# A change to a kernel

A Trainium2 kernel in raw Bass. Each change is traced through the code before it is run; then its result is given, and at the end why.

## The inputs

From the reference program:

~~~python
kernel_name = 'mk_gnn_preln_d4_gnn_r32_7e534f'
~~~

The reference program's inputs, by name, type and shape:

~~~text
x: float32 [3125, 128]
src: int32 [50000]
dst: int32 [50000]
edge_attr_32: float32 [50000, 32]
edge_attr_64: float32 [50000, 64]
edge_type_5: int32 [50000]
node_type_3: int32 [3125]
L0_gnn_We: float32 [3, 64, 128]
L0_gnn_be: float32 [3, 128]
L0_gnn_W1: float32 [3, 128, 128]
L0_gnn_b1: float32 [3, 128]
L0_gnn_W2: float32 [3, 128, 128]
L0_gnn_b2: float32 [3, 128]
L0_gnn_gamma: float32 [3, 128]
L0_gnn_beta: float32 [3, 128]
L1_gnn_WQ: float32 [5, 128, 128]
L1_gnn_WK: float32 [5, 128, 128]
L1_gnn_WV: float32 [5, 128, 128]
L1_gnn_a_vec: float32 [256]
L2_gnn_W_Q: float32 [3, 8, 16, 16]
L2_gnn_W_K: float32 [3, 8, 16, 16]
L2_gnn_W_V: float32 [3, 8, 16, 16]
L2_gnn_W_edge: float32 [5, 8, 16, 16]
L2_gnn_mu: float32 [8, 5]
L2_gnn_W_out: float32 [128, 128]
L2_gnn_b_out: float32 [128]
L2_gnn_ln1_g: float32 [128]
L2_gnn_ln1_b: float32 [128]
L2_gnn_W1: float32 [128, 512]
L2_gnn_b1: float32 [512]
L2_gnn_W2: float32 [512, 128]
L2_gnn_b2: float32 [128]
L2_gnn_ln2_g: float32 [128]
L2_gnn_ln2_b: float32 [128]
L3_gnn_W1: float32 [128, 288]
L3_gnn_b1: float32 [128]
L3_gnn_W2: float32 [128, 128]
L3_gnn_b2: float32 [128]
L3_gnn_Wu: float32 [128, 128]
L3_gnn_bu: float32 [128]
L3_gnn_gamma: float32 [128]
L3_gnn_beta: float32 [128]
~~~

## The kernel

This version passes the check below. Parts that the changes do not touch are left out, as marked.

~~~python
from contextlib import ExitStack
import numpy as np
import concourse.bass as bass
from concourse import mybir
F32 = mybir.dt.float32
I32 = mybir.dt.int32
BF16 = mybir.dt.bfloat16
U8 = mybir.dt.uint8
ALU = mybir.AluOpType
ACT = mybir.ActivationFunctionType
DVE, PE = mybir.EngineType.DVE, mybir.EngineType.PE
AX = mybir.AxisListType.X
P = 128
N, E, D = 3125, 50000, 128
NBLK = (N + P - 1) // P
NPAD = NBLK * P
LASTROWS = N - (NBLK - 1) * P
EA, EB = 64, 32
NREL, NTYPE, NHEAD = 5, 3, 8
HD = D // NHEAD
FF = 4 * D
EP, EC = 125, 400
B = 4
NT = -(-((E + NBLK * (P - 1)) // P) // (2 * B)) * 2 * B
NB = NT // B
# ... lines 26 to 41 left out
GRP = (NBLK + 3) // 4
NA = 18
# ... lines 44 to 46 left out
def build(nc, a, out):
    ctx = ExitStack()
    with ctx:
# ... lines 50 to 63 left out
        tab3 = dram("table_msg", [NPAD, D])
        ident = sb("ident", [P, P])
        iota_n = sb("iota_n", [P, P])
        ones = sb("ones", [P, P])
        tri = sb("tri", [P, P])
# ... lines 69 to 73 left out
        score = sb("score", [P, NT * NHEAD])
        X = sb("X", [P, NBLK, D])
        HA = sb("HA", [P, NBLK * (D + W2N)])
        H, AG = HA[:, 0:NPAD].rearrange("p (b d) -> p b d", b=NBLK), HA[:, NPAD:NBLK * (D + W2N)]
# ... lines 78 to 89 left out
        oh = sb("oh", [P, 4, B, P])
# ... lines 91 to 93 left out
        ear = sb("ear", [P, 2, B * P])
        small = sb("small", [P, 4, 64])
        small2 = sb("small2", [P, 4, 64])
        small3 = sb("small3", [P, 4, 64])
        small4 = sb("small4", [P, 4, 64])
        gm = sb("gm", [P, 4, B, 10])
        rz = sb("rz", [B * NHEAD, 4, P])
        sf = sb("sf", [B * NHEAD, 2, P])
        stat = sb("stat", [P, 4, 32])
        lnst = sb("lnst", [P, NBLK, 6])
        pcol = sb("pcol", [P, 2])
        wt = sb("wt", [P, 1300])
        bc = sb("bc", [P, 4, D])
        col = sb("col", [P, 16])
        b2row = sb("b2row", [1, D])
        ps = ctx.enter_context(nc.psum_tensor("ps", [P, 8, 512], F32))
        aren = arena[:, :]
        T = [aren[:, i * NPAD:(i + 1) * NPAD] for i in range(5)]
# ... lines 112 to 114 left out
        pn_full, pn_free = sem("node_psum_full"), sem("node_psum_free")
        ln_var, ln_std = sem("variance_ready"), sem("deviation_ready")
        w_in = sem("weights_in")
        t_out = sem("table_out")
# ... lines 119 to 123 left out
        rank_sem, trs_sem = sem("places_chain"), sem("tr_score_chain")
        bn_done = sem("feature_statistics")
# ... lines 126 to 132 stand in the diff
        rel_in = [sem(f"rel_values_in{h}") for h in range(4)]
        rel_out = [sem(f"rel_values_out{h}") for h in range(4)]
# ... lines 135 to 138 left out
        weight_set, vt_ps = sem("att_weight_set"), sem("value_rows_in_psum")
# ... lines 140 to 149 stand in the diff
            def to(self, stage):
                upto = STAGES.index(stage) + 1
                assert upto > self.n, stage
                while self.n < upto:
                    self.n += 1
                    self.eng.drain()
                    self.eng.sem_inc(joined, 1)
                    self.eng.wait_ge(joined, 5 * self.n)
# ... lines 158 to 201 left out
        def run(eng, stages, of=0, head=0):
            deep = max(lag for lag, _ in stages)
            lead = max(head, -(-deep // 4) + 1)
            def turn(r, s):
                parts = [body(t) for lag, body in stages for t in [Batch(r, s, of).back(lag)] if t.real()]
                parts = [part for part in parts if part is not None]
                while parts:
                    parts = [part for part in parts if next(part, "ended") != "ended"]
# ... lines 210 to 244 left out
        qp = Sems("mp", "onehot", "onehotT", "node", "added", "relu", "sums", "acc", gath=True, ea=True)
# ... lines 246 to 255 left out
        fin = sem("result_out")
# ... lines 257 to 277 left out
        agg3 = AG[:, 0:NBLK * (D + 1)].rearrange("p (b w) -> p b w", b=NBLK)
# ... lines 279 to 303 left out
        psf = ps[:, :, :].rearrange("p b c -> p (b c)")
        relsum = psf[:, 0:NPAD].rearrange("p (b d) -> p b d", b=NBLK)
        T3 = [t.rearrange("p (b d) -> p b d", b=NBLK) for t in T]
# ... lines 307 to 316 left out
        flat_ring, flat_msg = (v[:, :, :, :].rearrange("p a b d -> p (a b d)") for v in (ring, msg))
# ... lines 318 to 320 left out
        NP = [T[3 + i // 2][:, i % 2 * (NPAD // 2):(i % 2 + 1) * (NPAD // 2)].bitcast(BF16).rearrange("p (b d) -> p b d", b=NBLK) for i in range(3)]
        n_rest = T3[4][:, NBLK - 4:NBLK, :]
        NED = T[2][0:GT, 0:NG4 * (P + 1)].rearrange("p (g s) -> p g s", g=NG4)
        RSD = T[2][0:GT, 1024:1024 + NG4 * P].rearrange("p (g s) -> p g s", g=NG4)
        kwb = aren[:, NPAD + 1024:NPAD + 1024 + 8 * NREL * D].rearrange("p (s j c) -> p s j c", s=2, j=4)
# ... lines 326 to 332 stand in the diff
        sum_at = 0
        hid_at, out_at, back_at, xt_at = ([GRP + l * (2 * NG + 2 * GRP) + o for l in range(3)] for o in (0, NG, 2 * NG, 2 * NG + GRP))
        hid_done, scaled_act, xt_done = ([GRP + l * (NG + NA + GRP) + o for l in range(3)] for o in (0, NG, NG + NA))
        FULL0, FREE0 = xt_at[2] + GRP, xt_done[2]
# ... lines 337 to 344 left out
        def group_blocks(z):
            return range(4 * z, min(NBLK, 4 * z + 4))
# ... lines 347 to 350 left out
        def table_counts():
            full, free, made = {}, {}, {}
            f, a, d = FULL0, hs_act + NA, hs_dve + NBLK - NA
            for i in range(GRP + 2):
# ... lines 355 to 363 left out
                if i >= 2:
                    for b in group_blocks(i - 2):
                        f, a = f + 1, a + 1
                        full["e", b], free["e", b] = f, a
                    f, d = f + 1, d + 1
# ... lines 369 to 374 stand in the diff
                eng.wait_ge(cent, hs_dve + n - NA)
        def out_block(b):
            return ps[:, b // 4, b % 4 * D:b % 4 * D + D]
        def turned_group(z):
            return slice(z * 512, min(NPAD, z * 512 + 512)), min(512, NPAD - z * 512)
        HID_BANK, OUT_BANK = (7, 0, 1, 2), (3, 4, 5, 6)
        def blocks_scaled(eng, n, l):
            eng.wait_ge(pn_free, scaled_act[l] + min(n, NA))
# ... lines 383 to 386 left out
        def per_feature(v):
            return v.unsqueeze(1).to_broadcast([P, NBLK, D])
        block = ctx.enter_context(nc.Block())
        @block.sync
        def _(sp):
            join = Join(sp)
            w = [0]
            def load(dst, src, **how):
                w[0] += 16
                sp.dma_start(dst, src, **how).then_inc(w_in, 16)
            def landed():
                sp.wait_ge(w_in, w[0])
            def rowbc(q, src):
                load(bc[:, q, :], src.rearrange("(a d) -> a d", a=1).to_broadcast([P, D]))
            def column(j, src):
                load(col[:, j:j + 1], src.rearrange("(d a) -> d a", a=1))
            def table(tab, src, n):
                sp.dma_start(tab.rearrange("(b p) d -> p b d", p=P), src).then_inc(t_out, 16)
                sp.wait_ge(t_out, 16 * n)
# ... lines 406 to 499 left out
            sp.wait_ge(dve_made, gm_set)
            for h in range(NHEAD):
                s = slice(h * HD, (h + 1) * HD)
                load(WQV[s, :, h * HD:(h + 1) * HD], a["L2_gnn_W_Q"][:, h].rearrange("t d f -> d t f"))
                load(WQV[s, :, D + h * HD:D + (h + 1) * HD], a["L2_gnn_W_V"][:, h].rearrange("t d f -> d t f"))
                load(WKb[s, :, s], a["L2_gnn_W_K"][:, h].rearrange("t d f -> d t f"))
            for h in range(NHEAD):
                s = slice(h * HD, (h + 1) * HD)
# ... lines 508 to 513 stand in the diff
            t2b = tab2.rearrange("(b p r) (w d) -> b p r w d", p=P, r=NREL, w=2)
            for z in range(GRP + 1):
                if z < GRP:
                    for b in group_blocks(z):
                        sp.wait_ge(pn_free, free["qv", b // 2])
                        sp.dma_start(t2b[b][:, :, 1, :], T3[4][:, b, :].unsqueeze(1).to_broadcast([P, NREL, D])).then_inc(t_out, 16)
                if z:
                    for b in group_blocks(z - 1):
                        sp.wait_ge(pn_free, free["e", b])
                        sp.wait_ge(cent, made["e4", z - 1])
                        sp.dma_start(t2b[b][:, :, 0, :], kwb[:, (z - 1) % 2, b % 4, :].rearrange("p (r d) -> p r d", r=NREL)).then_inc(keys_out[(z - 1) % 2], 16)
            sp.wait_ge(keys_out[0], 16 * 13)
# ... lines 526 to 531 stand in the diff
                sp.dma_start(rz[:, k % 4], resets[k * B:(k + 1) * B].rearrange("t h s -> (t h) s")).then_inc(resets_in[k % 4], 16)
            for k in range(4):
                resets_of(k)
            for k in range(NB):
# ... lines 536 to 542 left out
            join.to("tr_zero")
            for k in range(NB):
                sp.wait_ge(values_out[k % 4], 16 * (k // 4 + 1))
# ... lines 546 to 591 stand in the diff
            pool.memset(ones[:, :], 1.0).then_inc(cst, 1)
            pool.iota(idx5[:, 0:NT], pattern=[[1, NT]], base=0, channel_multiplier=0).then_inc(cst, 1)
            pool.memset(ident[:, :], 0.0).then_inc(cst, 1)
            pool.memset(T[2][:, 0:2 * SC * REC], 0.0).then_inc(cst, 1)
            pool.iota(slotr[:, :, :], pattern=[[SC * P, 2], [P, SC]], base=NT * P, channel_multiplier=1).then_inc(cst, 1)
            pool.memset(tri[:, :], 1.0).then_inc(cst, 1)
            pool.memset(fillb, 0.0).then_inc(cst2, 1)
            pool.wait_ge(cst2, 1)
            pool.memset(fillb[:, :, EA + EB + 1:EA + EB + 2], -1.0).then_inc(cst2, 1)
# ... lines 601 to 644 left out
            for k in range(NB):
# ... lines 646 to 648 left out
                for j in range(B):
# ... lines 650 to 658 stand in the diff
            ch = Chain(dve, dve_ch)
            V = nc.vector
            norms = [0]
            def tt(o, x, y, op):
                return V.tensor_tensor(o, x, y, op)
            def norm(src, dst, relu=False, gb=False):
                for _ in norm_parts(src, dst, relu, gb):
                    pass
            def norm_parts(src, dst, relu=False, gb=False):
# ... lines 668 to 671 left out
                mean, var, gap = (stat[:, q, 0:NBLK] for q in (0, 1, 2))
# ... lines 673 to 870 left out
            def feature_sums():
                dve.wait_ge(bn_done, NBLK * (norms[0] + 1))
                m0, v0, m1, v1 = (lnst[:, :, c] for c in (1, 2, 4, 5))
                mean, var, gap = (stat[:, q, 0:NBLK] for q in (0, 1, 2))
                ch(tt(mean, m0, m1, ALU.add))
                ch(tt(gap, m0, m1, ALU.subtract))
                ch(tt(var, v0, v1, ALU.add))
                ch(tt(gap, gap, gap, ALU.mult))
                ch(V.scalar_tensor_tensor(var, gap, D / 4, var, ALU.mult, ALU.add))
                ch(V.tensor_scalar(var, var, 1.0 / D, LN_EPS, ALU.mult, ALU.add))
                norms[0] += 1
                dve.sem_inc(ln_var, 1)
                ch(V.tensor_scalar(mean, mean, 0.5, None, ALU.mult))
            def inverse_deviation():
                dve.wait_ge(ln_std, norms[0])
                ch(V.reciprocal(stat[:, 3, 0:NBLK], stat[:, 2, 0:NBLK]))
                dve.sem_inc(rstd_set, 1)
# ... lines 888 to 954 left out
            def split(parts, src, rest):
                ch(V.tensor_copy(parts[0], src))
                ch(tt(rest, src, parts[0], ALU.subtract))
                ch(V.tensor_copy(parts[1], rest))
                ch(tt(parts[2], rest, parts[1], ALU.subtract))
# ... lines 960 to 1109 left out
            for z in range(GRP):
                at, n = turned_group(z)
                dve.wait_ge(pn_free, FREE0 + z + 1)
                V.scalar_tensor_tensor(Xf[:, at], ps[:, z, 0:n], 0.0, Xf[:, at], ALU.max, ALU.add).then_inc(cent, 1)
            for z in range(GRP + 1):
                if z < GRP:
                    at, n = turned_group(z)
# ... lines 1117 to 1131 left out
            for i in range(GRP + 2):
                if i < GRP:
                    at, n = turned_group(i)
# ... lines 1135 to 1137 left out
                    for t in range(NTYPE):
                        V.scalar_tensor_tensor(MXT[:, i % 2, t, 0:n], TROW[:, at], float(t), ps[:, i % 2, 0:n], ALU.is_equal, ALU.mult).then_inc(cent, 1)
                z = i - 2
                if z >= 0:
                    b0, nz = 4 * z, len(group_blocks(z))
                    dve.wait_ge(pn_free, free["qv", group_units(z)[-1]])
                    split([v[:, b0:b0 + nz, :] for v in QB], Qn[:, b0:b0 + nz, :], q_rest[:, 0:nz, :])
                    dve.wait_ge(pn_full, full["e4", z])
                    if z >= 2:
# ... lines 1147 to 1152 stand in the diff
                dve.wait_ge(resets_in[t.s4], t.u * 16 + 16)
                if t.late(2):
                    dve.wait_ge(qm["back"], t.n - 1)
                V.tensor_tensor_scan(sf[:, t.h, :], rz[:, t.s4, :], ps[0:B * NHEAD, 4 + t.h, 0:P], 0.0, ALU.add, ALU.max).then_inc(qm["scanned"], 1)
            def end_onehots(t):
                if t.late(4):
                    dve.wait_ge(qm["sums"], t.n - 3)
                tt(oh[:, t.s4], iota_n[:, :].unsqueeze(1).to_broadcast([P, B, P]),
                   dl_end[:, bass.ds(t.k * B, B)].unsqueeze(2).to_broadcast([P, B, P]), ALU.is_equal).then_inc(qm["onehot"], 1)
# ... lines 1162 to 1183 left out
            def acc_pair(q, agg, w):
                def body(t):
                    dve.wait_ge(q["sums"], t.n + 1)
# ... lines 1187 to 1192 stand in the diff
                s = small3[:, t.s4, 0:B * NHEAD]
# ... lines 1194 to 1196 left out
                dve.wait_ge(qm["node"], t.k + 1)
# ... lines 1198 to 1218 left out
            def tr_logit(t):
# ... lines 1220 to 1232 left out
                dve.sem_inc(qt["logits"], 1)
            def tr_message(t):
                dve.wait_ge(qt["exp"], t.n + 1)
                dve.wait_ge(values_in[t.s4], t.u * 16 + 16)
                tt(msg[:, t.s4, :, 0:D].rearrange("p j (g d) -> p j g d", g=NHEAD),
# ... lines 1238 to 1278 stand in the diff
                if t.late(2):
                    dve.wait_ge(qp["node"], t.n - 1)
                V.tensor_scalar(oN[:, t.h], nrow[:, t.h], iota_p, None, ALU.is_equal).then_inc(qp["onehotT"], 1)
            def mp_add(t):
                dve.wait_ge(qp.gath[t.s4], t.u * (16 * B) + 16 * B)
                dve.wait_ge(qp["node"], t.n + 1)
                if t.late(2):
                    dve.wait_ge(qp["relu"], t.n - 1)
# ... lines 1287 to 1297 stand in the diff
            A = nc.scalar
            pn = [0]
            norms = [0]
            def evac(dst, func, bias=0.0, n=1, width=None):
                act.wait_ge(pn_full, FULL1 + pn[0] + 1)
                src = ps[:, 2 * (pn[0] % 2), 0:width]
                A.activation(dst, src, func, bias=bias).then_inc(pn_free, 1)
                pn[0] += 1
            def turned(dst):
                for g in range((NBLK + 3) // 4):
                    n = min(4, NBLK - 4 * g) * P
                    evac(dst[:, g * 512:g * 512 + n], ACT.Copy, width=n)
                act.wait_ge(pn_free, FREE1 + pn[0])
            def product(dst, func, bias):
                for g in range(NG):
                    evac(dst[:, g * G:(g + 1) * G], func, bias, width=G)
                act.wait_ge(pn_free, FREE1 + pn[0])
            def root():
                norms[0] += 1
                act.wait_ge(ln_var, norms[0])
                A.activation(stat[:, 2, 0:NBLK], stat[:, 1, 0:NBLK], ACT.Sqrt).then_inc(ln_std, 1)
# ... lines 1319 to 1323 left out
            def relu(q):
# ... lines 1325 to 1481 left out
            def tr_exp(t):
# ... lines 1483 to 1485 left out
                A.activation(msg[:, t.s4, :, D:W2N], small3[:, t.s4, 0:B * NHEAD].rearrange("p (j g) -> p j g", j=B), ACT.Exp).then_inc(qt["exp"], 1)
            def tr_rows_in(t):
                if t.late(4):
                    act.wait_ge(qt["onehotT"], t.n - 3)
# ... lines 1490 to 1544 stand in the diff
            M = nc.tensor
            pn = [0]
            def group():
                if pn[0] >= 2:
                    pe.wait_ge(pn_free, FREE1 + pn[0] - 1)
                pn[0] += 1
                return 2 * ((pn[0] - 1) % 2)
            def turn(src, cols=None):
                for g in range((NBLK + 3) // 4):
                    s = group()
                    for j in range(min(4, NBLK - 4 * g)):
                        o = ps[:, s, j * P:(j + 1) * P] if cols is None else ps[0:1, s, j * P:(j + 1) * P]
                        ins = M.transpose(o, src(4 * g + j), ident[:, :])
                    ins.then_inc(pn_full, 1)
            def turn_all(t):
                turn(lambda b: t[:, b, :])
            def product(*terms):
                for g in range(NG):
                    s = group()
                    for n, (w, x) in enumerate(terms):
                        ins = M.matmul(ps[:, s, 0:G], w, x[:, g * G:(g + 1) * G], start=(n == 0), stop=(n == len(terms) - 1))
                    ins.then_inc(pn_full, 1)
            def turned_back(t):
                turn(lambda b: t[:, b * P:(b + 1) * P])
# ... lines 1569 to 1893 left out
            run(pe, [(6, tr_into), (3, tr_lookups)])
# ... lines 1895 to 1932 stand in the diff
                if t.late(2):
                    pe.wait_ge(qp["added"], t.n - 1)
# ... lines 1935 to 1956 stand in the diff
        "L2_gnn_W_Q", "L2_gnn_W_K", "L2_gnn_W_V", "L2_gnn_W_edge", "L2_gnn_mu", "L2_gnn_W_out", "L2_gnn_b_out",
        "L2_gnn_ln1_g", "L2_gnn_ln1_b", "L2_gnn_W1", "L2_gnn_b1", "L2_gnn_W2", "L2_gnn_b2", "L2_gnn_ln2_g", "L2_gnn_ln2_b",
        "L3_gnn_b1", "L3_gnn_b2", "L3_gnn_bu", "L3_gnn_gamma", "L3_gnn_beta"]
_TURNED = {"WKT": ("L1_gnn_WK", (0, 2, 1)), "WQT": ("L1_gnn_WQ", (0, 2, 1)), "W3T": ("L3_gnn_W1", (1, 0)),
# ... lines 1961 to 1976 left out
~~~

## The check

Each version is built for the chip and then run in the instruction-level simulator with its race detector on. The run must end, and the outputs must be finite and agree with the reference within bounds. A version can fail by a data race, a semaphore race, a deadlock, NaN or inf, wrong values, a read of memory that it has not written, or a refusal by the build. The simulator fills memory that was never written with NaN and refuses most reads of bytes that still belong to an earlier tile.

## Change 1, to the kernel above

~~~diff
--- before.py
+++ after.py
@@ -126,7 +126,7 @@
         outs_set, cent, rstd_set = sem("layer_out_set"), sem("node_rows_set"), sem("inverse_deviation_set")
         resets_in = [sem(f"reset_rows_in{h}") for h in range(4)]
         dve_made, pe_made, act_made = sem("dve_made"), sem("pe_made"), sem("act_made")
-        (x_padded, h_ready, slot_fields, ends_set, ends_taken, relv_set, kq_set, sc_set, seg_in, seg_set, gm_set, comb_in, mr_set, node_parts) = range(1, 15)
+        (x_padded, h_ready, slot_fields, ends_set, ends_taken, relv_set, kq_set, sc_set, seg_in, seg_set, gm_set, comb_in, mr_set, mw_cleared, kron_cleared, node_parts) = range(1, 17)
         (rows_turned, ends_turned, relv_ps, kq_ps, sc_turned, seg_back, rel_sums, tr_sums) = range(1, 9)
         (dst_rows, src_rows, key_rows, ends_copied, seg_exp, comb_exp) = range(1, 7)
         rowsd_out = sem("slot_rows_out")
@@ -140,10 +140,7 @@
         nt_ps, nt_free = sem("node_terms_in_psum"), sem("node_terms_taken")
         STAGES = (["slots", "records"]
                   + ["rel_vectors", "tr_values"]
-                  + ["tr_zero", "trB", "tr_mean", "tr_meanT", "tr_mixT", "tr_mix", "tr_norm1", "tr_norm1T",
-                     "tr_hiddenT", "tr_ffT", "tr_ff", "tr_out"]
-                  + ["mp_weights", "mp_T", "mp_node", "mp_table", "mp", "mp_sumT", "mp_msgT", "mp_updT", "mp_upd",
-                     "mp_out"])
+                  + ["tr_zero"])
         class Join:
             def __init__(self, eng):
                 self.eng, self.n = eng, 0
@@ -326,7 +323,16 @@
         kvring = aren[:, NPAD:NPAD + 4 * B * 2 * D].rearrange("p (s j w) -> p s j w", s=4, j=B)
         MXP = T[3][:, 0:NBLK * 3 * NHEAD // 2].bitcast(BF16).rearrange("p (b i g) -> p b i g", b=NBLK, i=3)
         mx_rest = T[3][:, 2 * NPAD // 4:2 * NPAD // 4 + NBLK * NHEAD].rearrange("p (b g) -> p b g", b=NBLK)
-        densum = psf[:, NPAD:NPAD + NBLK * NHEAD].rearrange("p (b g) -> p b g", b=NBLK)
+        Hf = HA[:, 0:NPAD]
+        W_out, W_1, W_2 = wt[:, 0:D], wt[:, D:D + FF], wt[:, D + FF:D + 2 * FF]
+        bout_row, ln2b_row = wt[:, D + 2 * FF:2 * D + 2 * FF], tri[:, :]
+        MW = T[4][:, 1600:1600 + 5 * D]
+        mp_rows = T[4][:, 1600 + 5 * D:1600 + 8 * D].rearrange("p (q d) -> p q d", q=3)
+        W_c = MW[:, 3 * D:4 * D]
+        W2m, b2c, b2wide = flat_msg[:, 0:D], flat_msg[0:NBLK, D:2 * D], small2[:, 3, 0:NBLK]
+        KR = score[0:33, 0:NPAD]
+        DG = gm[:, :, :, :].rearrange("p a b c -> p (a b c)")[0:33, 0:P]
+        hidden = [v[:, 0:2048].rearrange("p (c n) -> p c n", c=4) for v in (oh[:, :, :, :].rearrange("p a b d -> p (a b d)"), flat_ring)]
         in_w = {}
         def layer(l):
             return 3 * D * (l % 2), 2 * (l % 2), 2 * (l % 2)
@@ -369,6 +375,64 @@
                     full["e4", i - 2], made["e4", i - 2] = f, d
             return full, free, made, f, a, d
         full, free, made, FULL1, FREE1, DVE1 = table_counts()
+        def tail_counts():
+            full, free, made = {}, {}, {}
+            f, a, d = FULL1, FREE1, DVE1
+            for i in range(GRP + 1):
+                if i < GRP:
+                    f, a, d = f + 1, a + 1, d + 1
+                    full["mean", i], free["mean", i], made["mean", i] = f, a, d
+                if i:
+                    f += 1
+                    full["mix", i - 1] = f
+            full["w2"], free["w2"], full["wc"], free["wc"] = f + 1, a + 1, f + 2, a + 2
+            f, a = f + 2, a + 2
+            free["s1"], made["mixed"], made["c1"], made["s1"] = a, d, d + GRP, d + GRP + NBLK
+            a, d = a + NA, d + GRP + 2 * NBLK - NA
+            made["h"], made["y"] = d, d + GRP
+            d += 2 * GRP
+            for i in range(GRP + 2):
+                if i < GRP:
+                    f, a = f + 1, a + 1
+                    full["ht", i], free["ht", i] = f, a
+                if 0 <= i - 1 < GRP:
+                    for c in range(4):
+                        f, a = f + 1, a + 1
+                        full["hid", i - 1, c], free["hid", i - 1, c] = f, a
+                if i >= 2:
+                    f += 1
+                    full["ff", i - 2] = f
+            free["s2"], made["c2"], made["x2"], made["c3"], made["s3"] = a, d, d + NBLK, d + NBLK + GRP, d + 2 * NBLK + GRP
+            a, d = a + NBLK, d + 3 * NBLK + GRP - NA
+            free["s3"], made["node"] = a, d
+            a, d = a + NA, d + GRP
+            for i in range(GRP + 1):
+                if i < GRP:
+                    f, a = f + 1, a + 1
+                    full["xt", i], free["xt", i] = f, a
+                if i:
+                    f, a = f + 2, a + 1
+                    full["tab", i - 1], free["tab", i - 1], full["node", i - 1] = f - 1, a, f
+            f, a = f + 1, a + 1
+            full["deg"], free["deg"] = f, a
+            for i in range(GRP + 1):
+                if i < GRP:
+                    f, a = f + 1, a + 1
+                    full["at", i], free["at", i] = f, a
+                if i:
+                    f += 1
+                    full["upd", i - 1] = f
+            free["s4"], made["upd"], made["c4"], made["out"] = a, d, d + GRP, d + GRP + NBLK
+            return full, free, made
+        tfull, tfree, tmade = tail_counts()
+        def mean_bank(z):
+            return 7 if z == 0 else z - 1
+        def by_group(z, buf):
+            return buf[:, 4 * z:4 * z + len(group_blocks(z)), :]
+        def scaled_upto(eng, n, which):
+            eng.wait_ge(pn_free, tfree[which] + min(n, NA))
+            if n > NA:
+                eng.wait_ge(cent, tmade[which] + n - NA)
         def h_scaled(eng, n):
             eng.wait_ge(pn_free, hs_act + min(n, NA))
             if n > NA:
@@ -508,6 +572,8 @@
                 load(WEb[s, :, s], a["L2_gnn_W_edge"][:, h].rearrange("t d f -> d t f"))
             load(muv, a["L2_gnn_mu"].rearrange("h r -> (h r)").rearrange("(a c) -> a c", a=1).to_broadcast([P, NHEAD * NREL]))
             sp.wait_ge(dve_made, mr_set)
+            load(bout_row, a["L2_gnn_b_out"].rearrange("(a d) -> a d", a=1).to_broadcast([P, D]))
+            load(ln2b_row, a["L2_gnn_ln2_b"].rearrange("(a d) -> a d", a=1).to_broadcast([P, D]))
             load(types, a["node_type_3"].rearrange("(a n) -> a n", a=1).to_broadcast([P, N]))
             in_w["tr"] = w[0]
             landed()
@@ -526,6 +592,24 @@
             sp.wait_ge(keys_out[1], 16 * 12)
             sp.wait_ge(t_out, 16 * (7 + NBLK))
             join.to("tr_values")
+            load(W_out, a["L2_gnn_W_out"])
+            load(W_1, a["L2_gnn_W1"])
+            load(W_2.rearrange("p (c n) -> p c n", c=4), a["L2_gnn_W2"].rearrange("(c p) n -> p c n", p=P))
+            for c in range(4):
+                column(1 + c, a["L2_gnn_b1"][c * P:(c + 1) * P])
+            column(5, a["L2_gnn_ln1_b"])
+            column(6, a["L3_gnn_b2"])
+            for q, v in enumerate((a["L2_gnn_ln1_g"], a["L2_gnn_ln1_b"], a["L2_gnn_b2"], a["L2_gnn_ln2_g"])):
+                rowbc(q, v)
+            load(MW[:, D:2 * D], a["W3T"][0:D, :])
+            load(MW[:, 2 * D:3 * D], a["W3T"][D:2 * D, :])
+            load(MW[:, 3 * D:4 * D], a["W32T"])
+            load(MW[:, 4 * D:5 * D], a["WuT"])
+            for q, v in enumerate((a["L3_gnn_gamma"], a["L3_gnn_beta"], a["L3_gnn_b1"])):
+                load(mp_rows[:, q, :], v.rearrange("(a d) -> a d", a=1).to_broadcast([P, D]))
+            sp.wait_ge(dve_made, mw_cleared)
+            load(MW[0:EB, 0:D], a["W3T"][2 * D:2 * D + EB, :])
+            in_w["tail"] = w[0]
             def resets_of(k):
                 if k >= 4:
                     sp.wait_ge(qm["scanned"], k - 3)
@@ -546,46 +630,26 @@
                 if k >= 4:
                     sp.wait_ge(qt["messages"], k - 3)
                 sp.dma_start(ring[:, k % 4, :, 0:D], vals[k].rearrange("p (j d) -> p j d", j=B)).then_inc(values_in[k % 4], 16)
-            join.to("trB")
-            load(wt[:, 0:D], a["L2_gnn_W_out"])
-            load(wt[:, D:D + FF], a["L2_gnn_W1"])
-            load(wt[:, D + FF:D + 2 * FF].rearrange("p (c n) -> p c n", c=4), a["L2_gnn_W2"].rearrange("(c p) n -> p c n", p=P))
-            column(0, a["L2_gnn_b_out"])
-            for c in range(4):
-                column(1 + c, a["L2_gnn_b1"][c * P:(c + 1) * P])
-            column(5, a["L2_gnn_b2"])
-            rowbc(0, a["L2_gnn_ln1_g"])
-            rowbc(1, a["L2_gnn_ln1_b"])
             landed()
-            join.to("tr_norm1")
-            rowbc(0, a["L2_gnn_ln2_g"])
-            rowbc(1, a["L2_gnn_ln2_b"])
-            landed()
-            join.to("tr_out")
-            load(wt[0:EB, 0:D], a["W3T"][2 * D:2 * D + EB, :])
-            load(wt[:, D:2 * D], a["W3T"][0:D, :])
-            load(wt[:, 2 * D:3 * D], a["W3T"][D:2 * D, :])
-            load(wt[:, 3 * D:4 * D], a["W32T"])
-            load(wt[:, 4 * D:5 * D], a["WuT"])
-            column(0, a["L3_gnn_bu"])
-            load(b2row[:, :], a["L3_gnn_b2"].rearrange("(a d) -> a d", a=1))
-            rowbc(0, a["L3_gnn_gamma"])
-            rowbc(1, a["L3_gnn_beta"])
-            rowbc(2, a["L3_gnn_b1"])
-            landed()
-            join.to("mp_node")
-            table(tab3, T3[1], 8 + NBLK)
-            join.to("mp_table")
+            sp.wait_ge(dve_made, kron_cleared)
+            load(KR[32:33, :].rearrange("p (b d) -> p b d", b=NBLK), a["L3_gnn_bu"].rearrange("(a c d) -> a c d", a=1, c=1).to_broadcast([1, NBLK, D]))
+            in_w["kron"] = w[0]
+            t3v = tab3.rearrange("(b p) d -> p b d", p=P)
+            for z in range(GRP):
+                sp.wait_ge(pn_free, tfree["tab", z])
+                sp.dma_start(by_group(z, t3v), by_group(z, T3[0])).then_inc(t_out, 16)
             def attrs3(t):
                 if t.late(2):
                     sp.wait_ge(qp["node"], t.n - 1)
                 sp.dma_start(ear[0:EB, t.h, :], eat[bass.ds(t.k, 1), EA:EAB, :].rearrange("a p c -> p (a c)")).then_inc(qp.ea[t.h], 16)
             run(sp, [(0, attrs3)])
-            join.to("mp_out")
             ov = out[0:(NBLK - 1) * P, :].rearrange("(b p) d -> p b d", p=P)
-            sp.dma_start(ov, X[:, 0:NBLK - 1, :]).then_inc(fin, 16)
+            for z0, z1 in ((0, 3), (3, 5), (5, 6)):
+                sp.wait_ge(cent, tmade["out"] + z1)
+                sp.dma_start(ov[:, 4 * z0:4 * z1, :], X[:, 4 * z0:4 * z1, :]).then_inc(fin, 16)
+            sp.wait_ge(cent, tmade["out"] + GRP)
             sp.dma_start(out[(NBLK - 1) * P:N, :], X[0:LASTROWS, NBLK - 1, :]).then_inc(fin, 16)
-            sp.wait_ge(fin, 32)
+            sp.wait_ge(fin, 64)
         @block.gpsimd
         def _(pool):
             join = Join(pool)
@@ -650,9 +714,8 @@
                     pool.indirect_dma_start(
                         out=kvring[:, k % 4, j, :], out_offset=None, in_=tab2[:, :],
                         in_offset=bass.IndirectOffsetOnAxis(ap=idx5[:, k * B + j:k * B + j + 1], axis=0)).then_inc(qm.gath[k % 4], 16)
-            join.to("mp_table")
+            pool.wait_ge(t_out, 16 * (7 + NBLK + GRP))
             gathers(qp, "added", tab3, D, idx1)
-            join.to("mp_out")
         @block.vector
         def _(dve):
             join = Join(dve)
@@ -1147,6 +1210,8 @@
                         dve.wait_ge(keys_out[z % 2], 16 * 4 * (z // 2))
                     V.tensor_copy(kwb[:, z % 2, 0:nz, 4 * D:], ps[:, 7, 0:nz * D].rearrange("p (j d) -> p j d", j=nz)).then_inc(cent, 1)
             dve.wait_ge(cent, DVE1)
+            ch(tt(H[:, :, :], H[:, :, :], per_feature(bout_row), ALU.add))
+            ch(tt(X[:, :, :], X[:, :, :], per_feature(ln2b_row), ALU.add))
             ch_acc = Steps(dve, qm["ch_acc"], 2)
             def scan_max(t):
                 dve.wait_ge(qm["rows"], t.n + 1)
@@ -1187,6 +1252,8 @@
                     yield from accumulate(q, t, into(agg, w), lambda j: ps[:, 4 + 2 * t.h + j // 2, (j % 2) * 256:(j % 2) * 256 + w])
                 return body
             join.to("tr_values")
+            ch(V.memset(MW[:, 0:D], 0.0))
+            dve.sem_inc(dve_made, 1)
             ch_tr = Steps(dve, trs_sem, 3)
             def tr_score(t):
                 ch_tr.start(t.k)
@@ -1238,41 +1305,82 @@
                    ring[:, t.s4, :, 0:D].rearrange("p j (g d) -> p j g d", g=NHEAD),
                    msg[:, t.s4, :, D:W2N].unsqueeze(3).to_broadcast([P, B, NHEAD, HD]), ALU.mult).then_inc(qt["messages"], 1)
             run(dve, [(5, tr_message), (4, onehots(qt["onehot"], qt["sums"], oh)), (3, tr_logit), (2, tr_dst_onehots)])
+            dve.wait_ge(w_in, in_w["tail"])
+            ch(V.tensor_scalar(b2wide, ones[:, 0:NBLK], col[:, 6:7], None, ALU.mult))
+            ch(tt(bc[:, 2, :], bc[:, 2, :], bc[:, 1, :], ALU.add))
             dve.wait_ge(pe_made, tr_sums)
-            den = densum
-            rden = T[4][:, 0:NBLK * NHEAD].rearrange("p (b g) -> p b g", b=NBLK)
-            ch(V.tensor_scalar(rden, den, 1e-10, None, ALU.add))
+            rden = T[4][:, 0:NBLK * NHEAD]
+            ch(V.tensor_scalar(rden, psf[:, NPAD:NPAD + NBLK * NHEAD], 1e-10, None, ALU.add))
             ch(V.reciprocal(rden, rden))
-            for g in range(NHEAD):
-                s = slice(g * HD, (g + 1) * HD)
-                ch(tt(T3[0][:, :, s], relsum[:, :, s], rden[:, :, g:g + 1].to_broadcast([P, NBLK, HD]), ALU.mult))
-            join.to("trB")
-            join.to("tr_mix")
-            ch(tt(T3[2], T3[3], H[:, :, :], ALU.add))
-            norm(T3[2], T3[0], gb=True)
-            join.to("tr_norm1")
-            join.to("tr_ff")
-            ch(tt(T3[3], T3[3], T3[0], ALU.add))
-            norm(T3[3], T3[1], gb=True)
-            ch(tt(X[:, :, :], X[:, :, :], T3[1], ALU.add))
-            norm(X[:, :, :], H[:, :, :], relu=True)
+            for z in range(GRP):
+                at, n = turned_group(z)
+                h0, nh = 4 * z * NHEAD, len(group_blocks(z)) * NHEAD
+                tt(T[2][:, at].rearrange("p (g d) -> p g d", d=HD), ps[:, z, 0:n].rearrange("p (g d) -> p g d", d=HD),
+                   rden[:, h0:h0 + nh].unsqueeze(2).to_broadcast([P, nh, HD]), ALU.mult).then_inc(cent, 1)
+            def rows_plus(which, ready, at_count, dst, src, bank):
+                for z in range(GRP + 1):
+                    if z < GRP:
+                        at, n = turned_group(z)
+                        dve.wait_ge(pn_full, tfull[ready, z])
+                        which(dst[:, at], src[:, at], ps[:, bank(z), 0:n]).then_inc(cent, 1)
+                    if z:
+                        dve.wait_ge(cent, at_count + z)
+                        for b in group_blocks(z - 1):
+                            V.bn_stats(lnst[:, b, :], dst[:, b * D:(b + 1) * D]).then_inc(bn_done, 1)
+                feature_sums()
+            def centre(src, gamma):
+                for b in range(NBLK):
+                    V.scalar_tensor_tensor(T3[0][:, b, :], src[:, b, :], stat[:, 0, b:b + 1], gamma, ALU.subtract, ALU.mult).then_inc(cent, 1)
+                    if b == 5:
+                        inverse_deviation()
+            def plus(o, x, y):
+                return tt(o, x, y, ALU.add)
+            rows_plus(plus, "mix", tmade["mixed"], T[3], Hf, mean_bank)
+            centre(T3[3], bc[:, 0, :])
+            for b in range(NA, NBLK):
+                dve.wait_ge(cent, tmade["c1"] + b + 1)
+                V.tensor_scalar(T3[0][:, b, :], T3[0][:, b, :], stat[:, 3, b:b + 1], None, ALU.mult).then_inc(cent, 1)
+            for z in range(GRP):
+                scaled_upto(dve, min(NBLK, 4 * z + 4), "s1")
+                n = len(group_blocks(z))
+                tt(by_group(z, T3[2]), by_group(z, T3[0]), bc[:, 2, :].unsqueeze(1).to_broadcast([P, n, D]), ALU.add).then_inc(cent, 1)
+            ch(V.memset(KR, 0.0))
+            dve.sem_inc(dve_made, 1)
+            dve.wait_ge(pn_free, tfree["wc"])
+            ch(tt(KR[0:NBLK, :].rearrange("p (b d) -> p b d", b=NBLK), ident[0:NBLK, 0:NBLK].unsqueeze(2).to_broadcast([NBLK, NBLK, D]),
+                  b2c.unsqueeze(1).to_broadcast([NBLK, NBLK, D]), ALU.mult))
+            ch(V.memset(DG, 1.0))
+            ch(V.memset(ear[:, :, :], 0.0))
             ch(V.memset(AG[:, :], 0.0))
             ch(V.memset(msg[:, :, :, D:D + 1], 1.0))
-            ch(V.memset(wt[:, 0:D], 0.0))
-            ch(V.memset(ear[:, :, :], 0.0))
-            join.to("tr_out")
-            join.to("mp_T")
-            for g in range((NBLK + 3) // 4):
-                n = min(4, NBLK - 4 * g)
-                dve.wait_ge(nt_ps, g + 1)
-                tt(T3[2][:, 4 * g:4 * g + n, :], ps[:, 4 + g % 2, 0:n * P].rearrange("p (b d) -> p b d", b=n),
-                   bc[:, 2, :].unsqueeze(1).to_broadcast([P, n, D]), ALU.add).then_inc(nt_free, 1)
-            dve.wait_ge(nt_free, (NBLK + 3) // 4)
-            join.to("mp_table")
-            for b0 in range(0, NBLK, 4):
-                n = min(4, NBLK - b0)
-                split([v[:, b0:b0 + n, :] for v in NP], T3[2][:, b0:b0 + n, :], n_rest[:, 0:n, :])
+            rows_plus(plus, "ff", tmade["y"], T[3], T[2], lambda z: 6 + z % 2)
+            centre(T3[3], bc[:, 3, :])
+            for z in range(GRP + 1):
+                if z < GRP:
+                    dve.wait_ge(pn_free, tfree["s2"] + min(NBLK, 4 * z + 4))
+                    tt(by_group(z, X), by_group(z, X), by_group(z, T3[0]), ALU.add).then_inc(cent, 1)
+                if z:
+                    dve.wait_ge(cent, tmade["x2"] + z)
+                    for b in group_blocks(z - 1):
+                        V.bn_stats(lnst[:, b, :], X[:, b, :]).then_inc(bn_done, 1)
+            feature_sums()
+            for b in range(NBLK):
+                V.tensor_scalar(H[:, b, :], X[:, b, :], stat[:, 0, b:b + 1], 0.0, ALU.subtract, ALU.max).then_inc(cent, 1)
+                if b == 5:
+                    inverse_deviation()
+            for b in range(NA, NBLK):
+                dve.wait_ge(cent, tmade["c3"] + b + 1)
+                V.tensor_scalar(H[:, b, :], H[:, b, :], stat[:, 3, b:b + 1], None, ALU.mult).then_inc(cent, 1)
+            for z in range(GRP):
+                at, n = turned_group(z)
+                nz = len(group_blocks(z))
+                dve.wait_ge(pn_full, tfull["node", z])
+                tt(by_group(z, T3[2]), ps[:, 4 + z % 2, 0:n].rearrange("p (b d) -> p b d", b=nz),
+                   mp_rows[:, 2, :].unsqueeze(1).to_broadcast([P, nz, D]), ALU.add).then_inc(cent, 1)
+                dve.wait_ge(cent, tmade["node"] + z + 1)
+                split([by_group(z, v) for v in NP], by_group(z, T3[2]), n_rest[:, 0:nz, :])
             dve.sem_inc(dve_made, 1)
+            ch(tt(X[:, :, :], X[:, :, :], per_feature(mp_rows[:, 1, :]), ALU.add))
             def mp_dst_onehots(t):
                 t3 = Batch(t.r, t.s, 3)
                 dve.wait_ge(drin[t.s4], t3.u * 16 + 16)
@@ -1287,11 +1395,13 @@
                 tt(mraw[:, t.h], ps[:, 2 + t.h, :].rearrange("p (j d) -> p j d", j=B), ring[:, t.s4, :, 0:D], ALU.add).then_inc(qp["added"], 1)
             run(dve, [(5, acc_pair(qp, agg3, D + 1)), (3, mp_add), (1, mp_dst_onehots), (1, onehots(qp["onehot"], qp["sums"], oh))])
             dve.wait_ge(qp["acc"], NB * B)
-            join.to("mp_upd")
-            ch(tt(T3[3], T3[2], H[:, :, :], ALU.add))
-            norm(T3[3], T3[0], gb=True)
-            ch(tt(X[:, :, :], X[:, :, :], T3[0], ALU.add))
-            join.to("mp_out")
+            def relu_plus(o, x, y):
+                return V.scalar_tensor_tensor(o, y, 0.0, x, ALU.max, ALU.add)
+            rows_plus(relu_plus, "upd", tmade["upd"], T[3], Hf, lambda z: 2 + z % 2)
+            centre(T3[3], mp_rows[:, 0, :])
+            for z in range(GRP):
+                dve.wait_ge(pn_free, tfree["s4"] + min(NBLK, 4 * z + 4))
+                tt(by_group(z, X), by_group(z, X), by_group(z, T3[0]), ALU.add).then_inc(cent, 1)
         @block.scalar
         def _(act):
             join = Join(act)
@@ -1490,55 +1600,57 @@
                 act.dma_start(drow[:, t.s4], slotrow[1:2, bass.ds(t.k * B, B), :].rearrange("w t s -> w (t s)")
                               .to_broadcast([P, B * P])).then_inc(drin[t.s4], 16)
             run(act, [(0, tr_rows_in), (4, tr_exp)])
-            join.to("tr_mean")
-            turned(T[1])
-            join.to("tr_meanT")
-            product(T[2], ACT.Identity, col[:, 0:1])
-            join.to("tr_mixT")
-            turned(T[3])
-            join.to("tr_mix")
-            root()
-            join.to("tr_norm1")
-            turned(T[1])
-            join.to("tr_norm1T")
-            hid = [T[2], T[3], T[4], AG[:, 0:NPAD]]
-            for c in range(4):
-                product(hid[c], ACT.Gelu, col[:, 1 + c:2 + c])
-            join.to("tr_hiddenT")
-            product(T[1], ACT.Identity, col[:, 5:6])
-            join.to("tr_ffT")
-            turned(T[3])
-            join.to("tr_ff")
-            root()
-            root()
-            join.to("mp_weights")
-            turned(T[0])
-            join.to("mp_T")
-            turned(T[1])
-            join.to("mp_table")
+            act.wait_ge(w_in, in_w["tail"])
+            for z in range(GRP):
+                at, n = turned_group(z)
+                act.wait_ge(pn_full, tfull["mean", z])
+                A.activation(T[1][:, at], ps[:, mean_bank(z), 0:n], ACT.Copy).then_inc(pn_free, 1)
+            act.wait_ge(pn_full, tfull["w2"])
+            A.activation(W2m, ps[:, 6, 0:D], ACT.Copy).then_inc(pn_free, 1)
+            act.wait_ge(pn_full, tfull["wc"])
+            A.activation(W_c, ps[:, 6, D:2 * D], ACT.Copy)
+            A.activation(b2c, ps[0:NBLK, 6, 2 * D:3 * D], ACT.Copy).then_inc(pn_free, 1)
+            def scale(buf, count, upto):
+                root()
+                act.wait_ge(rstd_set, norms[0] - 1)
+                for b in range(upto):
+                    act.wait_ge(cent, count + b + 1)
+                    A.activation(buf[:, b, :], buf[:, b, :], ACT.Copy, scale=stat[:, 3, b:b + 1]).then_inc(pn_free, 1)
+            scale(T3[0], tmade["c1"], NA)
+            for i in range(GRP + 1):
+                if i < GRP:
+                    at, n = turned_group(i)
+                    act.wait_ge(pn_full, tfull["ht", i])
+                    A.activation(T[1][:, at], ps[:, i % 2, 0:n], ACT.Identity, bias=col[:, 5:6]).then_inc(pn_free, 1)
+                if i:
+                    at, n = turned_group(i - 1)
+                    for c in range(4):
+                        act.wait_ge(pn_full, tfull["hid", i - 1, c])
+                        A.activation(hidden[(i - 1) % 2][:, c, 0:n], ps[:, 2 + c, 0:n], ACT.Gelu, bias=col[:, 1 + c:2 + c]).then_inc(pn_free, 1)
+            scale(T3[0], tmade["c2"], NBLK)
+            scale(H, tmade["c3"], NA)
+            for i in range(GRP + 1):
+                if i < GRP:
+                    at, n = turned_group(i)
+                    act.wait_ge(pn_full, tfull["xt", i])
+                    A.activation(T[1][:, at], ps[:, i % 2, 0:n], ACT.Copy).then_inc(pn_free, 1)
+                if i:
+                    at, n = turned_group(i - 1)
+                    act.wait_ge(pn_full, tfull["tab", i - 1])
+                    A.activation(T[0][:, at], ps[:, 2 + (i - 1) % 2, 0:n], ACT.Copy).then_inc(pn_free, 1)
             def mp_rows_in(t):
                 if t.late(2):
                     act.wait_ge(qp["onehotT"], t.n - 1)
                 act.dma_start(nrow[:, t.h], slotrow[1:2, bass.ds(t.k * B, B), :].rearrange("w t s -> w (t s)")
                               .to_broadcast([P, B * P])).then_inc(drin[t.s4], 16)
             run(act, [(0, mp_rows_in), (4, relu(qp))])
-            join.to("mp")
-            turned(T[3])
-            for g in range((NBLK + 3) // 4):
-                n = min(4, NBLK - 4 * g) * P
-                act.wait_ge(pn_full, FULL1 + pn[0] + 1)
-                A.activation(T[4][0:1, g * 512:g * 512 + n], ps[0:1, 2 * (pn[0] % 2), 0:n], ACT.Copy).then_inc(pn_free, 1)
-                pn[0] += 1
-            act.wait_ge(pn_free, FREE1 + pn[0])
-            join.to("mp_sumT")
-            product(T[0], ACT.Copy, 0.0)
-            join.to("mp_msgT")
-            product(T[1], ACT.Relu, col[:, 0:1])
-            join.to("mp_updT")
-            turned(T[2])
-            join.to("mp_upd")
-            root()
-            join.to("mp_out")
+            act.wait_ge(pn_full, tfull["deg"])
+            A.activation(DG[0:NBLK, :], ps[0:NBLK, 7, 0:P], ACT.Copy).then_inc(pn_free, 1)
+            for z in range(GRP):
+                at, n = turned_group(z)
+                act.wait_ge(pn_full, tfull["at", z])
+                A.activation(T[1][:, at], ps[:, z % 2, 0:n], ACT.Copy).then_inc(pn_free, 1)
+            scale(T3[0], tmade["c4"], NBLK)
         @block.tensor
         def _(pe):
             join = Join(pe)
@@ -1895,38 +2007,68 @@
             for z in range(7):
                 ins = M.matmul(ps[:, z, :], zero_b, any_b, start=False, stop=True)
             ins.then_inc(pe_made, 1)
-            join.to("tr_mean")
-            turn_all(T3[0])
-            join.to("tr_meanT")
-            product((wt[:, 0:D], T[1]))
-            join.to("tr_mixT")
-            turned_back(T[2])
-            join.to("tr_norm1")
-            turn_all(T3[0])
-            join.to("tr_norm1T")
-            for c in range(4):
-                product((wt[:, D + c * D:D + (c + 1) * D], T[1]))
-            join.to("tr_hiddenT")
-            hid = [T[2], T[3], T[4], AG[:, 0:NPAD]]
-            product(*[(wt[:, D + FF + c * D:D + FF + (c + 1) * D], hid[c]) for c in range(4)])
-            join.to("tr_ffT")
-            turned_back(T[1])
-            join.to("mp_weights")
-            turn_all(H)
-            join.to("mp_T")
-            for g in range((NBLK + 3) // 4):
-                s, n = group(), min(4, NBLK - 4 * g)
-                for j in range(n):
-                    hb = T[0][:, (4 * g + j) * P:(4 * g + j + 1) * P]
-                    ins = M.matmul(ps[:, s, j * P:(j + 1) * P], hb, wt[:, D:2 * D], start=True, stop=True)
-                ins.then_inc(pn_full, 1)
-                if g >= 2:
-                    pe.wait_ge(nt_free, g - 1)
-                for j in range(n):
-                    hb = T[0][:, (4 * g + j) * P:(4 * g + j + 1) * P]
-                    ins = M.matmul(ps[:, 4 + g % 2, j * P:(j + 1) * P], hb, wt[:, 2 * D:3 * D], start=True, stop=True)
-                ins.then_inc(nt_ps, 1)
-            join.to("mp_table")
+            pe.wait_ge(w_in, in_w["tail"])
+            for i in range(GRP + 1):
+                if i < GRP:
+                    pe.wait_ge(cent, tmade["mean", i])
+                    for b in group_blocks(i):
+                        ins = M.transpose(ps[:, mean_bank(i), (b % 4) * P:(b % 4) * P + P], T3[2][:, b, :], ident[:, :])
+                    ins.then_inc(pn_full, 1)
+                if i:
+                    z = i - 1
+                    pe.wait_ge(pn_free, tfree["mean", z])
+                    for b in group_blocks(z):
+                        ins = M.matmul(ps[:, mean_bank(z), (b % 4) * D:(b % 4) * D + D], T[1][:, b * P:(b + 1) * P], W_out, start=True, stop=True)
+                    ins.then_inc(pn_full, 1)
+            M.transpose(ps[:, 6, 0:D], MW[:, 3 * D:4 * D], ident[:, :]).then_inc(pn_full, 1)
+            pe.wait_ge(pn_free, tfree["w2"])
+            M.matmul(ps[:, 6, D:2 * D], W2m, MW[:, 4 * D:5 * D], start=True, stop=True)
+            M.matmul(ps[0:NBLK, 6, 2 * D:3 * D], b2wide, MW[:, 4 * D:5 * D], start=True, stop=True).then_inc(pn_full, 1)
+            for i in range(GRP + 2):
+                if i < GRP:
+                    scaled_upto(pe, min(NBLK, 4 * i + 4), "s1")
+                    if i >= 2:
+                        pe.wait_ge(pn_free, tfree["ht", i - 2])
+                    for b in group_blocks(i):
+                        ins = M.transpose(ps[:, i % 2, (b % 4) * P:(b % 4) * P + P], T3[0][:, b, :], ident[:, :])
+                    ins.then_inc(pn_full, 1)
+                z = i - 1
+                if 0 <= z < GRP:
+                    at, n = turned_group(z)
+                    pe.wait_ge(pn_free, tfree["ht", z])
+                    for c in range(4):
+                        if z:
+                            pe.wait_ge(pn_free, tfree["hid", z - 1, c])
+                        M.matmul(ps[:, 2 + c, 0:n], W_1[:, c * D:(c + 1) * D], T[1][:, at], start=True, stop=True).then_inc(pn_full, 1)
+                z = i - 2
+                if z >= 0:
+                    pe.wait_ge(pn_free, tfree["hid", z, 3])
+                    if z >= 2:
+                        pe.wait_ge(cent, tmade["y"] + z - 1)
+                    for b in group_blocks(z):
+                        o = (b % 4) * D
+                        for c in range(4):
+                            ins = M.matmul(ps[:, 6 + z % 2, o:o + D], hidden[z % 2][:, c, o:o + P], W_2[:, c * D:(c + 1) * D],
+                                           start=(c == 0), stop=(c == 3))
+                    ins.then_inc(pn_full, 1)
+            for i in range(GRP + 1):
+                if i < GRP:
+                    scaled_upto(pe, min(NBLK, 4 * i + 4), "s3")
+                    if i >= 2:
+                        pe.wait_ge(pn_free, tfree["xt", i - 2])
+                    for b in group_blocks(i):
+                        ins = M.transpose(ps[:, i % 2, (b % 4) * P:(b % 4) * P + P], H[:, b, :], ident[:, :])
+                    ins.then_inc(pn_full, 1)
+                if i:
+                    z = i - 1
+                    pe.wait_ge(pn_free, tfree["xt", z])
+                    if z >= 2:
+                        pe.wait_ge(pn_free, tfree["tab", z - 2])
+                        pe.wait_ge(cent, tmade["node"] + z - 1)
+                    for w, bank in ((1, 2 + z % 2), (2, 4 + z % 2)):
+                        for b in group_blocks(z):
+                            ins = M.matmul(ps[:, bank, (b % 4) * D:(b % 4) * D + D], T[1][:, b * P:(b + 1) * P], MW[:, w * D:(w + 1) * D], start=True, stop=True)
+                        ins.then_inc(pn_full, 1)
             def nd_mp(t):
                 pe.wait_ge(qp["onehotT"], t.n + 1)
                 pe.wait_ge(qp.ea[t.h], t.i * 16 + 16)
@@ -1935,22 +2077,32 @@
                 blocks = blocks_of(pe, PE, t)
                 for j in range(B):
                     o = ps[:, 2 + t.h, j * P:(j + 1) * P]
-                    M.matmul(o, ear[:, t.h, j * P:(j + 1) * P], wt[:, 0:D], start=True, stop=False)
+                    M.matmul(o, ear[:, t.h, j * P:(j + 1) * P], MW[:, 0:D], start=True, stop=False)
                     for i in range(3):
                         ins = M.matmul(o, oN[:, t.h, j * P:(j + 1) * P], rows_at(NP[i], D)(blocks[j]), start=False, stop=(i == 2))
                 ins.then_inc(qp["node"], 1)
             pe.wait_ge(dve_made, node_parts)
             run(pe, [(4, sums(qp, D + 1, pair(D + 1))), (2, nd_mp)])
-            join.to("mp")
-            turn(lambda b: agg3[:, b, 0:D])
-            turn(lambda b: agg3[:, b, D:D + 1], cols=1)
-            join.to("mp_sumT")
-            product((wt[:, 3 * D:4 * D], T[3]), (b2row[0:1, :], T[4][0:1]))
-            join.to("mp_msgT")
-            product((wt[:, 4 * D:5 * D], T[0]))
-            join.to("mp_updT")
-            turned_back(T[1])
-            join.to("mp_out")
+            pe.wait_ge(qp["acc"], NB * B)
+            pe.wait_ge(w_in, in_w["kron"])
+            M.transpose(ps[0:NBLK, 7, 0:P], agg3[:, :, D], ident[:, :]).then_inc(pn_full, 1)
+            for i in range(GRP + 1):
+                if i < GRP:
+                    if i >= 2:
+                        pe.wait_ge(pn_free, tfree["at", i - 2])
+                    for b in group_blocks(i):
+                        ins = M.transpose(ps[:, i % 2, (b % 4) * P:(b % 4) * P + P], agg3[:, b, 0:D], ident[:, :])
+                    ins.then_inc(pn_full, 1)
+                if i:
+                    z = i - 1
+                    pe.wait_ge(pn_free, tfree["at", z])
+                    if z >= 2:
+                        pe.wait_ge(cent, tmade["upd"] + z - 1)
+                    for b in group_blocks(z):
+                        o = ps[:, 2 + z % 2, (b % 4) * D:(b % 4) * D + D]
+                        M.matmul(o, DG, KR[:, b * D:(b + 1) * D], start=True, stop=False)
+                        ins = M.matmul(o, T[1][:, b * P:(b + 1) * P], W_c, start=False, stop=True)
+                    ins.then_inc(pn_full, 1)
 _INS = ["x", "src", "dst", "edge_attr_32", "edge_attr_64", "edge_type_5", "node_type_3",
         "L0_gnn_We", "L0_gnn_be", "L0_gnn_W1", "L0_gnn_b1", "L0_gnn_W2", "L0_gnn_b2", "L0_gnn_gamma", "L0_gnn_beta",
         "L1_gnn_WV", "L1_gnn_a_vec",
~~~

### Trace

1. Hunks in order.
   - The `dve_made` numbering gains `mw_cleared` and `kron_cleared`. `STAGES` ends at `tr_zero`.
   - New views: `wt` pieces, `tri` as a row, `T[4]` 1600:2624, `flat_msg`, `small2`, `score` as `KR`, `gm` as `DG`, and `oh`/ring as `hidden`.
   - `tail_counts` sets numbers for `pn_full`, `pn_free` and `cent`.
   - sp: early weight loads, the kron row, table groups, and output in four DMAs.
   - pool: waits on `t_out`.
   - DVE, ACT, PE: the tail is pipelined by groups over banks 0 to 7, in place of joins.

2. Constants: NBLK=25, NPAD=3200, GRP=7, NA=18, LASTROWS=53, NT=416.
   - `wt` is 1300 wide and the last piece ends at 2D+2FF=1280.
   - `MW` is `T[4]` 1600:2240 and `mp_rows` is 2240:2624. `NP[2]` takes 0:1600 and `n_rest` takes 2688:3200, so they are disjoint.
   - `KR` needs 3200 of 416·8=3328 columns. `DG` needs 128 of 160. `oh` is exactly 2048.

3. `dve_made`: thirteen names up to `mr_set`, then 14, 15, 16. DVE increments after the `MW` memset, after the `KR` memset and after the node splits, in that order. sp reaches its `mw_cleared` wait after the same join that precedes the memset, so it cannot block.

4. Does `cent` agree? Let d be the count after the seven mean groups.
   - Mix rows add 7, so c1=d+7. Centre adds 25, so s1=d+32. Blocks 18..24 add 7, so h=d+39, against the formula d+7+50-18=d+39.
   - h adds 7, giving y. The ff rows add 7, giving c2. Then +25 x2, +7 c3, +25 s3 and +7 node, which is c2+64; the formula gives 75+7-18=64.
   - Node adds 7, giving upd. Then +7 c4 and +25 out. All agree.

5. `pn_full` and `pn_free`.
   - PE issues mean i, then mix i-1. Then w2 and one increment for the pair in wc.
   - Next come ht i, four hid i-1, ff i-2. Then xt i, tab i-1, node i-1. Then deg, at i, upd i-1. This is the order of `tail_counts`.
   - ACT frees mean 7, w2, wc, 18 for s1, ht/hid, 25 for s2, 18 for s3, xt/tab, deg, at, 25 for s4. It matches, and only ACT increments `pn_free` in this part.

6. Banks in the mean part. `relsum` fills banks 0..5 and 128 columns of bank 6; the denominators lie behind it in bank 6.
   - PE writes group 0 to bank 7 after mean 0. Group 1 goes to bank 0 after `made["mean",1]`, when DVE has read banks 0 and 1. Group 6 goes to bank 5.
   - Bank 6 is written by the W2 transpose only after mean 6; `rden` was read before that. Mix z reuses `mean_bank(z)` after ACT freed it.

7. Banks in the FF part. Transposes use 0/1, hidden 2..5, ff 6/7.
   - Scaling waits on `cent` c1, so every mix read is over. Hid z waits for `tfree["hid", z-1, c]`.
   - Ff z=2 waits for `cent` y+1, the DVE read of group 0.
   - Does ACT overwrite `hidden[z%2]` early? It waits for full hid z, which PE issues after ff z-2. The Trainium skill's TensorE page says matmuls complete in program order, so this closes.

8. Node part: xt in 0/1, tab 2/3, node 4/5. For z=2, PE waits for tab 0 and `cent` node+1. At z=0 banks 2..5 were emptied by ACT before scaling s3. In the end part, deg takes bank 7 after `qp["acc"]` = NB*B, and upd z=2 waits for `cent` upd+1. No collision.

9. Same-engine reads on DVE: `rows_plus(plus, "ff", ...)` reads `T[2]`, written by adds that have no own wait at z=0. The VectorE page warns that a read after write needs a semaphore, or an intervening op. Between them stand several `ch` operations, and `feature_sums` shows `ch` finishing its wait before `sem_inc`. VectorE is a strict FIFO, so the adds are done. Elsewhere `bn_stats` waits `at_count + z`, and blocks 18..24 wait `c1+b+1`.

10. Is `b2c` damaged? It is flat `msg` columns 128:256, and the memset of `msg[..., D:D+1]` hits column 128. DVE reads `b2c` into `KR` through `ch` before that memset. `W2m` is last read by PE before the wc wait. Closed.

11. `W_c` is written over `MW[:, 3D:4D]` after the PE transpose and after `full["wc"]`. Its activation has no increment, but the next ACT instruction has one, on a strict FIFO queue. The bank 6 reads end likewise before ff 0.

12. Values.
    - `W2m`.T @ WuT equals W32T @ WuT. `b2wide` is b2 per partition, so `b2c` holds b2·Wu on 25 rows.
    - `DG` rows 0..24 are degrees, rows 25..31 meet zero rows of `KR`, and row 32 is one against bu. The sum is Wu(W32·agg+deg·b2)+bu, then ReLU plus H.
    - b_out is added to H before mix. ln2_b and the last beta are added to X. ln1_b enters through `col` 5 for the transposed side and through `bc` 2, with the FF bias, for the residual. H takes max before the positive deviation factor.

13. Reuse of T buffers.
    - `T[0]` is centred again at c4 while the table DMAs once read it. The pool waits for 16·(7+25+7)=624, gathers follow, and DVE has consumed all gathers.
    - `T[3]` holds `NP` until the loop ends; DVE waits for full upd.
    - `ear` is cleared before the table groups are freed to sp. `MW` rows 32.. are zero, and rows 0:32 load after the clear.

14. Norm handshake: `root` waits `ln_var`, `inverse_deviation` waits `ln_std`, ACT then waits `rstd_set >= norms[0]-1`. The offset depends on how many earlier norms used plain `norm`; those lines are left out. ACT reaches each root without needing a later DVE step, so no cycle appears.

15. Early loads: `bout_row` and `ln2b_row` land after `mr_set`, and the others after the `tr_values` join. Earlier readers of `wt` 1152:1280, `tri`, `col` and `bc` are in left-out lines. `WQV`, `WKb` and `WEb` feed tables built before the join. `in_w["tail"]` is exact, since the kron load is issued only after `landed()`.

16. Output: three DMAs wait for out+3, +5, +6 and the last for +7, which is 4·16=64 on `fin`. `STAGES` is cut, and every printed join to a removed stage is gone.

17. Weighing: all printed counts, banks and lifetimes close. The riskiest new access is PE writing `mean_bank(i)` over live sums, closed by `pe.wait_ge(cent, tmade["mean", i])`. What remains is the unseen use of `wt`/`tri` and the norm offset. The forecast is a pass.

Verdict before the run: it passes the check (chance of passing: 80 in 100).

### Result

The version deadlocked.

~~~text
DeadlockException: Deadlock detected!
simulate(): machine quiescent with 40 timeline(s) still parked — deadlock:
  core 0 I-1614: parked on SemWait { wait: SyncWait { sync_type: semaphore, id: 100, ant_name: Some("joined"), wait_mode: sem_ge_imm, wait_value: Some(25), wait_reg: None }, receive_overhead_ns: 0 }
  core 0 I-17635: parked on SemWait { wait: SyncWait { sync_type: semaphore, id: 100, ant_name: Some("joined"), wait_mode: sem_ge_imm, wait_value: Some(25), wait_reg: None }, receive_overhead_ns: 11 }
  core 0 I-21058: parked on SemWait { wait: SyncWait { sync_type: semaphore, id: 100, ant_name: Some("joined"), wait_mode: sem_ge_imm, wait_value: Some(25), wait_reg: None }, receive_overhead_ns: 4 }
  core 0 I-28401: parked on SemWait { wait: SyncWait { sync_type: semaphore, id: 100, ant_name: Some("joined"), wait_mode: sem_ge_imm, wait_value: Some(25), wait_reg: None }, receive_overhead_ns: 29 }
~~~

## Trying a fix

Four instructions are parked on `joined` >= 25. `Join.to` waits for `5 * self.n`, so 25 is the fifth stage, `tr_zero`, and one of the five engines never adds its increment. The old pool body ended with `join.to("mp_table")`, whose loop also passed through `tr_zero`. The change replaced it by `pool.wait_ge(t_out, 16 * (7 + NBLK + GRP))`, which asks for 624. sp supplies the last seven of those transfers only after its own `join.to("tr_zero")`, so pool and the four others wait on each other. Pool's earlier joins likely stand in left-out lines, since 20 was passed. A repair can supply pool's fifth increment between its `tab2` gathers and this wait.

~~~diff
--- before.py
+++ after.py
@@ -715,4 +715,5 @@
                         out=kvring[:, k % 4, j, :], out_offset=None, in_=tab2[:, :],
                         in_offset=bass.IndirectOffsetOnAxis(ap=idx5[:, k * B + j:k * B + j + 1], axis=0)).then_inc(qm.gath[k % 4], 16)
+            join.to("tr_zero")
             pool.wait_ge(t_out, 16 * (7 + NBLK + GRP))
             gathers(qp, "added", tab3, D, idx1)
~~~

Pool then drains and increments `joined` after its `tab2` gathers, where the old join crossed `tr_zero`, so the count reaches 25 and sp can go on to the table groups that make `t_out` 624. No new count arises. The risk lies in the tail, which has not yet run: the offset of `rstd_set`, the reuse of `wt` and `tri` rows, and DVE reads ordered only through `ch`. The printed counts agree, so a pass is more likely than not. Chance of passing: 72 in 100.

The patched version passed the check.

The run confirms that Pool's missing arrival was the fault and that the tail passes in the simulator; it was not run on a chip. The patch cures it: Pool now arrives after its `kvring` gathers, where the old join first crossed `tr_zero`, and nothing of the change is given up. The cause's remark on DVE, ACT and PE, like the one on Pool's earlier joins, rests on left-out lines. The old Pool body did not end with `join.to("mp_table")`: that join stood before the `tab3` gathers, and `join.to("mp_out")` ended the body.

## Why change 1 failed

The rule comes from the code: `Join.to` counts five arrivals for each stage, so every engine must arrive at every stage kept in `STAGES`. Before the change the `while self.n < upto` loop protected Pool, because a join to a later stage also made the arrivals at those it had skipped. A chip would hang too, since the wait cannot be met; the Trainium skill's page on debugging hangs names unsatisfiable semaphore waits as a usual cause.

The trace in hindsight. Step 16 stopped short: "`STAGES` is cut, and every printed join to a removed stage is gone." The sentence checked only that no name was left dangling. It did not ask which earlier, kept stages those joins had carried. Step 1 listed Pool's new `t_out` wait but left out the two joins removed from Pool's body.

The printed `while self.n < upto`, sync's kept `join.to("tr_zero")` and `5 * self.n` would have raised the question. A Pool arrival before the `kvring` gathers would likely hang as well, because sync joins `tr_zero` only after its loop of reset rows, which waits on `qm["scanned"]`; that the scans need those gathers rests on left-out lines.

Step 13 counted 624 correctly but did not follow those increments back to sync's join. Step 17 is the false step: it says "all printed counts, banks and lifetimes close", but the count of `joined` was never made, and its list of remaining risks leaves the joins out.

Steps 9 and 11 argued completion from "strict FIFO". The VectorE page says a dependent read on the same engine needs a semaphore or one intervening op. For step 9 the waits inside the intervening `ch` ops serve; for step 11 the increment on the next ACT instruction covers the activation before it, and PE reads `W_c` only after waits on `pn_free` counts that later ACT instructions supply.

To carry over. When a join that advances through several stages is deleted from one engine, list for each remaining stage every engine's arrival and compare the total with the awaited count. Then follow the replacement wait back to its producers, and check that none of them stands behind a stage at which the waiting engine has not yet arrived.
